# A change to a kernel

A Trainium2 kernel in raw Bass. Each change is traced through the code before it is run; then its result is given, and at the end why.

## The inputs

The reference program's inputs, by name, type and shape:

~~~text
L0_attn_x: float32 [16, 256, 128]
L0_attn_w: float32 [384, 128]
L0_attn_w_out: float32 [128, 128]
L0_ffn_Wqkv: float32 [6, 128, 3072]
L0_ffn_q_scale: float32 [6, 64]
L0_ffn_k_scale: float32 [6, 64]
L0_ffn_Wo: float32 [6, 1024, 128]
L0_ffn_ln_g: float32 [6, 128]
L0_ffn_ln_b: float32 [6, 128]
L0_ffn_W1: float32 [6, 128, 682]
L0_ffn_b1: float32 [6, 682]
L0_ffn_W2: float32 [6, 341, 128]
L0_ffn_b2: float32 [6, 128]
~~~

## The kernel

This version passes the check below. Parts that the changes do not touch are left out, as marked.

~~~python
from contextlib import ExitStack
import numpy as np
import concourse.bass as bass
from concourse import mybir
from concourse.alu_op_type import AluOpType as ALU
F32 = mybir.dt.float32
F32R = mybir.dt.float32r
BF16 = mybir.dt.bfloat16
I32 = mybir.dt.int32
ACT = mybir.ActivationFunctionType
AX = mybir.AxisListType
P = 128
NB, T, D = 16, 256, 128
NT = T // P
DEPTH, HEADS, DH, WIN = 6, 16, 64, 32
INNER = HEADS * DH
FF = int(D * 4 * 2 / 3)
FFB = [(0, 128), (128, 128), (256, FF - 256)]
LH = 8
EPS_LN, EPS_L2SQ, EPS_K = 1e-5, 1e-24, 1e-6
RSQRT_SEED = float(0x5F3759DF)
NEWTON = 3
CUBIC = 0.375
RSQ_STEPS = 10
ROPE_RING = 3
AHEAD = 3
V_DMAS = 10
GRP = 2 * T
ORDER = {
    "pe": """
        proj.0 proj.1 tr.2' pt.3'' w1.1''' tr.3' ot.1'' pv.3'' proj.2 proj.3 tr.4' w1.2''' ot.2'' tr.5'
        proj.4 ot.3'' tr.6' w2.0''' tr.7' proj.5 proj.6 qk.0' wo.0'' qk.1' proj.7 v.0 mean.0'' pt.0' qk.2'
        v.1 v.2 var.0'' pt.1' pv.0' qk.3' v.3 ln.0'' pt.2' tr.0 pv.1' w1.0'' ot.0' tr.1 pv.2' """,
    "act": """
        xs.0 wa.1 wa.2 tr.0' qk.3'' w1.0''' tr.1' ot.0'' proj.0 proj.1 tr.2' pt.3'' w1.1''' ot.1'' tr.3'
        mk.0' proj.2 tr.4' proj.3 w1.2''' wc.2''' ot.2'' tr.5' proj.4 tr.6' ot.3'' tr.7' proj.5 proj.6 mk.1'
        qk.0' x1.0'' wc.0'' proj.7 mk.2' v.0 mean.0'' qk.1' pt.0' v.1 mk.3' qk.2' v.2 pt.1' v.3 ln.0''
        wc.1'' pt.2' wc.3''' """,
    "dve": """
        xs.0 wa.1 wa.2 pv.2'' w1.0''' sums.0 sums.1 proj.0 proj.1 w1.1''' pv.3'' proj.2 w1.2''' sums.2
        sums.3 proj.3 proj.4 w2.0''' sums.4 proj.5 qk.0' proj.6 sums.5 sums.6 x1.0'' qk.1' proj.7 mean.0''
        sums.7 qk.2' var.0'' rsqrt.0 pv.0' ln.0'' qk.3' pv.1' """,
    "pool": """
        norm.6' add.0 add.1 add.2 norm.7' add.3 add.4 norm.0 add.5 norm.1 norm.2 add.6 norm.3 norm.4 add.7
        norm.5 """,
}
def order(engine):
    for word in ORDER[engine].split():
        kind, i = word.rstrip("'").split(".")
        yield kind, int(i), word.count("'")
def fills(*kinds):
    return [(k, i) for lag in range(4) for k, i, g in order("pe") if g == lag and k in kinds]
PROJ_ORDER = fills("proj", "v")
TRB_ORDER = fills("pt", "ot")
class Count:
    def __init__(self, sem, per):
        self.sem, self.per = sem, per
    def at(self, batch, n):
        return batch * self.per + n
def build(nc, x_in, w_in, w_out_in, Wqkv, q_scale, k_scale, Wo, ln_g, ln_b, W1, b1, W2, b2,
          rotary, masks, ident_in, pick_in, gather_in, seg_in, out):
    ctx = ExitStack()
    with ctx:
# ... lines 64 to 67 left out
        def sem(name):
            return ctx.enter_context(nc.semaphore(name))
# ... lines 70 to 73 left out
        X = sb("X", [P, NB * T])
        wqkv_raw = sb("wqkv_raw", [P, 3 * INNER])
# ... lines 76 to 79 left out
        qks_raw = sb("qks_raw", [P, 2, DH])
        wqkv_hi = sb("wqkv_hi", [P, 3 * INNER], F32R)
        wqkv_lo = sb("wqkv_lo", [P, 3 * INNER], F32R)
        wo = sb("wo", [P, 8, D])
        w1 = sb("w1", [P, 2 * FF])
        w2 = sb("w2", [P, 3, D])
        vec = sb("vec", [P, 9])
        rot = sb("rot", [P, NT, 4, DH])
        rots = sb("rots", [P, NT, 4, DH])
# ... lines 89 to 100 left out
        ss = sb("ss", [P, 64 + NT])
        rsq_i = sb("rsq_i", [P, 64 + NT], I32)
        rsq_s = sb("rsq_s", [P, 64 + NT])
        rinv = sb("rinv", [P, 64 + NT])
        qT = sb("qT", [P, 8, T])
        kT = sb("kT", [P, 8, WIN + T])
        V = sb("V", [P, 4, 2, 4, 2, DH + 1])
        Vt = sb("Vt", [P, NT, 2, 4, 2, DH + 1])
# ... lines 109 to 127 left out
        rsq_x = b_c[:, 0:64 + NT]
        rsq_t = b_c[:, 128:128 + 64 + NT]
        rsq_y = b_c[:, 256:256 + 64 + NT]
        qTf = qT[:].rearrange("p a b -> p (a b)")
        kTf = kT[:].rearrange("p a b -> p (a b)")
        Vf = V[:].rearrange("p a b c d e -> p (a b c d e)")
        pick = wo[:]
        gather = ropes[:, 0:2, :].rearrange("p a b -> p (a b)").rearrange("p (m n) -> p m n", m=LH)
        la_w = gel[:].rearrange("p a b -> p (a b)").rearrange("p (m n) -> p m n", m=4)
        OTf = OT[:].rearrange("p a b -> p (a b)")
        la_x, la_q, la_kn, la_y = (qTf[:, i * 512:(i + 1) * 512] for i in range(4))
        la_k = [kTf[:, i * 512:(i + 1) * 512] for i in range(2)]
        la_v = [OTf[:, i * 512:(i + 1) * 512] for i in range(2)]
        la_qn = [OTf[:, 1024:1536], OTf[:, 1536:2048]]
        la_seg = kTf[:, 1024:1536]
        la_w_rows = w2[:]
        X1 = qn[:].rearrange("p a b -> p (a b)").rearrange("p (t c) -> p t c", c=D)
        ln_tmp = Vf[:, 0:NB * NT * D].rearrange("p (t c) -> p t c", c=D)
        ln_sq = [b[:, 0:2, :].rearrange("p a b -> p (a b)").rearrange("p (t c) -> p t c", c=D) for b in (sq, ropec)]
# ... lines 147 to 152 stand in the diff
        ln_step = sem("ln_step")
        ln_sqd = sem("ln_sqd")
        ln_tr = sem("ln_tr")
        ln_cp = sem("ln_cp")
        la_wt = sem("la_wt")
        la_wc = sem("la_wc")
        la_step = per_batch("la_step", 9)
        la_pe = per_batch("la_pe", 4)
        la_act = per_batch("la_act", 3)
        la_yc = per_batch("la_yc", 1)
        la_po = per_batch("la_po", 1)
        la_xin = per_batch("la_xin", 16)
        la_vb = per_batch("la_vb", 8)
        la_kv = per_batch("la_kv", 8)
        la_sc = per_batch("la_sc", 8)
# ... lines 168 to 177 left out
        w_hi = sem("w_hi")
        w_lo = sem("w_lo")
# ... lines 180 to 186 left out
        proj_full = per_batch("proj_full", 12)
        squared = per_batch("squared", 8)
        roped = per_batch("roped", 8)
# ... lines 190 to 215 left out
        c_xn = per_batch("c_xn", 1)
        c_gelu = per_batch("c_gelu", 3)
        c_h = per_batch("c_h", 3)
        c_x2 = per_batch("c_x2", 1)
        out_rows = out.rearrange("b (t p) c -> p (b t) c", p=P)
        vb_bank = [bank[2], bank[4], bank[5]]
        block = ctx.enter_context(nc.Block())
        LA_STEPS = NB * T // GRP
        def la_pipeline(eng, head, channels):
            for piece in head(1, 1):
                piece()
            channels(1, 1, head(2, 0), False)
            channels(2, 0, head(3, 1), True)
            with eng.Fori(1, LA_STEPS // 2 - 1) as j:
                channels(2 * j + 1, 1, head(2 * j + 2, 0), True)
# ... lines 231 to 246 stand in the diff
            for g in range(3, NB):
                body(last + g + 1, g, (0, 1, 2, 3), None, {2: DEPTH - 1, 3: DEPTH - 1})
            body(last + NB + 1, 0, (1, 2, 3), None, {2: DEPTH - 1, 3: DEPTH - 1}, end=1)
            body(last + NB + 2, 1, (2, 3), None, {2: DEPTH - 1, 3: DEPTH - 1}, end=2)
            body(last + NB + 3, 2, (3,), None, {3: DEPTH - 1})
        def is_first(layer):
# ... lines 253 to 266 stand in the diff
                        step(n - lag, conv_c[1], i)
                    continue
                if kind == "rsqrt":
                    if 0 in lags or 2 in lags:
                        step(n, 0 in lags, 2 in lags)
                elif lag in lags:
                    if kind in ("proj", "v"):
                        step(n - lag, i, layer)
                    elif kind == "ln":
                        step(n - lag, n, c_layers[lag])
                    elif kind in ("wo", "w1", "w2"):
# ... lines 278 to 283 stand in the diff
        def chunk(c):
            return (c // 2) % 2, c % 2, c // 4
        def heads8(ap):
            return ap.rearrange("p (h d) -> p h d", h=8)
        def halves(ap):
            return ap.rearrange("p (h a d) -> p h a d", h=8, a=2)
        def table(t, i):
# ... lines 291 to 296 stand in the diff
                eng.sem_inc(held, 1)
        def bank_free(eng, a, n):
            kind, i = PROJ_ORDER[n - 2]
            batch = a if n >= 2 else a - 1
            if kind == "proj":
                eng.wait_ge(roped.sem, roped.at(batch, i + 1))
            else:
# ... lines 304 to 309 stand in the diff
                sp.sem_inc(s.sem, s.per)
            sp.sem_inc(start, 1)
            for k in range(4):
                rows = slice(8 * k, 8 * k + 8)
                sp.dma_start(X1[:, rows, :], x_in.rearrange("b (t p) c -> p (b t) c", p=P)[:, rows, :]).then_inc(x_in_sem[k], 16)
            sp.dma_start(ident[:], ident_in).then_inc(const_in, 16)
            sp.dma_start(la_w_rows, w_in.rearrange("(m p) c -> p m c", p=P)).then_inc(la_const_in, 16)
            sp.dma_start(la_w[:, 3, :], w_out_in).then_inc(la_const_in, 16)
            sp.dma_start(pick, pick_in).then_inc(la_const_in, 16)
            sp.dma_start(gather, gather_in).then_inc(la_const_in, 16)
            sp.dma_start(la_seg, seg_in).then_inc(la_const_in, 16)
            sp.dma_start(rot[:], rotary).then_inc(const_in, 16)
            sp.dma_start(mask_f[:], masks).then_inc(const_in, 16)
            def load_weights(layer):
                def col(name, i, src, n=P):
                    sp.dma_start(vec_raw[0:n, i:i + 1], src).then_inc(w_in_sem, 16)
                one = slice(layer, layer + 1) if isinstance(layer, int) else bass.ds(layer, 1)
                sp.dma_start(wqkv_raw[:], Wqkv[one].rearrange("l p n -> p (l n)")).then_inc(w_in_sem, 16)
# ... lines 328 to 340 left out
                sp.dma_start(qks_raw[:, 0, :], q_scale[one].broadcast_to([P, DH])).then_inc(w_in_sem, 16)
                sp.dma_start(qks_raw[:, 1, :], k_scale[one].broadcast_to([P, DH])).then_inc(w_in_sem, 16)
            load_weights(0)
            sp.wait_ge(ln_cp, 8)
            with sp.Fori(0, NB * T // GRP) as i:
                sp.wait_ge(la_pe.sem, la_pe.at(i, 3))
                sp.dma_start(la_x, X[:, bass.ds(i * GRP, GRP)]).then_inc(la_xin.sem, 16)
            sp.wait_ge(la_out.sem, la_out.at(NB * T // GRP, 1))
# ... lines 349 to 353 left out
                sp.dma_start(xraw[0:64, :], X[0:64, place(g)]).then_inc(x_loaded.sem, 16)
                sp.dma_start(xraw[64:P, 1:T], X[64:P, bass.ds(g * T, T - 1)]).then_inc(x_loaded.sem, 16)
            def place_v(n):
                sp.wait_ge(v_copied.sem, v_copied.at(n, 4))
                sp.wait_ge(o_full.sem, o_full.at(n - 1, 4))
                for mo in range(2):
                    half = 64 * mo
                    def move(dst, pair, odd, src, tiles, rows):
                        d = V[dst:dst + rows].rearrange("p (t w) o j r c -> p t w o (j r c)", w=2)[:, tiles, pair, odd]
                        v = Vt[src:src + rows].rearrange("p t m j r c -> p t m (j r c)")
                        v = v[:, 0:1, mo] if tiles == slice(1, 2) and src == P - WIN else v[:, tiles, mo]
                        sp.dma_start(d, v).then_inc(v_placed.sem, 16)
                    both = slice(0, 2)
                    move(half, 0, 1, 0, both, 64)
                    move(half, 1, 1, 64, both, 64)
# ... lines 369 to 375 stand in the diff
                        sp.wait_ge(c_x1.sem, c_x1.at(n - 2, 1))
                    sp.dma_start(xres[:], X[:, place(wrap(g - 1))]).then_inc(xres_loaded.sem, 16)
                if has_a:
                    sp.wait_ge(xs_lo_done.sem, xs_lo_done.at(n, 1))
                    load_x(wrap(g + 1))
                if has_d:
                    sp.wait_ge(c_x2.sem, c_x2.at(n - 3, 1))
                    sp.dma_start(X[:, place(wrap(g - 3))], x2[:]).then_inc(x_stored.sem, 16)
                if has_a:
                    place_v(n)
                if end == 1:
                    sp.wait_ge(x_loaded.sem, x_loaded.at(DEPTH * NB + 1, 32))
                    sp.wait_ge(trA_full.sem, trA_full.at(DEPTH * NB, 8))
                    sp.wait_ge(x1_saved, 16)
                    sp.dma_start(X1, out_rows).then_inc(x1_back, 16)
                if end == 2:
                    for k in range(7):
                        store_out(k)
            def store_out(k):
                sp.wait_ge(fin_add, k + 1)
                rows = slice(4 * k, 4 * k + 4)
                sp.dma_start(out_rows[:, rows, :], X1[:, rows, :]).then_inc(fin_dma, 16)
            def wrap(g):
                if isinstance(g, int):
                    return g % NB
                return (g + NB) % NB
            def loads(layer):
                hold(sp, sp_held, w_lo, 3 * layer)
# ... lines 404 to 406 left out
            pipeline(sp, body, loads=loads)
            sp.wait_ge(x_stored.sem, x_stored.at(DEPTH * NB, 16))
# ... lines 409 to 411 left out
        def _(pe):
            pe.wait_ge(start, 1)
            pe.wait_ge(const_in, 3 * 16)
            def rows_to_X(first, norm_steps):
                for k in range(8):
                    pe.wait_ge(ln_step, first + norm_steps[k // 2])
                    if first or k >= 2:
                        pe.wait_ge(ln_cp, (8 if first else 0) + k - 1 if not (first and k < 2) else 8)
# ... lines 420 to 479 left out
            pe.matmul(b_sim[:], identb[:], maskb[:, 0, :].unsqueeze(1).broadcast_to([P, 8, 2 * WIN]),
                      start=True, stop=True).then_inc(sim_begun, 1)
            def a_proj(a, c, layer):
                kind, hh, t = chunk(c)
                n = PROJ_ORDER.index(("proj", c))
                if layer is not None and c in (0, 2):
                    pe.wait_ge(w_lo, 3 * layer + c // 2 + 1)
# ... lines 487 to 489 left out
                cols = slice(kind * INNER + hh * 512, kind * INNER + hh * 512 + 512)
                rows = slice(t * P, t * P + P)
                o = b_proj[n % 2][:]
                pe.matmul(o, xs_hi[:, rows], wqkv_hi[:, cols], start=True, stop=False)
                pe.matmul(o, xs_hi[:, rows], wqkv_lo[:, cols], start=False, stop=False)
                pe.matmul(o, xs_lo[:, rows], wqkv_hi[:, cols], start=False, stop=True).then_inc(proj_full.sem, 1)
            def a_v(a, i, layer):
                t, mo = i // 2, i % 2
                n = PROJ_ORDER.index(("v", i))
                if layer is not None and i == 0:
                    pe.wait_ge(w_lo, 3 * layer + 3)
                bank_free(pe, a, n)
                rows = slice(t * P, t * P + P)
# ... lines 503 to 505 left out
                pe.matmul(o, xs_hi[:, rows], wv(wqkv_hi), start=True, stop=False)
                pe.matmul(o, xs_hi[:, rows], wv(wqkv_lo), start=False, stop=False)
                pe.matmul(o, xs_lo[:, rows], wv(wqkv_hi), start=False, stop=True).then_inc(proj_full.sem, 1)
# ... lines 509 to 528 left out
            def b_pt(b, u):
                pe.wait_ge(p_ready.sem, p_ready.at(b, u + 1))
                trB_free(b, "pt", u)
# ... lines 532 to 534 left out
            def trB_free(b, kind, u):
                at = TRB_ORDER.index((kind, u))
                k, n = TRB_ORDER[at - 1]
                batch = b if at else b - 1
                if k == "pt":
# ... lines 540 to 542 left out
            def b_pv(b, u):
# ... lines 544 to 548 left out
                for j in range(4):
                    for w in range(4):
                        for slot in range(2):
                            rows = slice(64 * slot, 64 * slot + 64)
# ... lines 553 to 558 left out
            def b_ot(b, u):
                pe.wait_ge(on_done.sem, on_done.at(b, u + 1))
                trB_free(b, "ot", u)
# ... lines 562 to 575 left out
            def c_var_(c, _):
                pe.wait_ge(c_d.sem, c_d.at(c, 1))
                pe.wait_ge(c_dsq.sem, c_dsq.at(c, 1))
                for t in range(NT):
                    mm = pe.matmul(b_c[:, t:t + 1], dsq[:, t * P:(t + 1) * P], mean_w[:, 0:1], start=True, stop=True)
                mm.then_inc(c_full.sem, 1)
            def c_ln_(c, n, layer):
                pe.wait_ge(rsq_step.sem, rsq_step.at(n, RSQ_STEPS))
                for t in range(NT):
                    mm = pe.matmul(b_c[:, t * P:(t + 1) * P], rinv[:, 64 + t:65 + t].broadcast_to([P, P]), ident[:],
                                   start=True, stop=True)
                mm.then_inc(c_full.sem, 1)
            def c_w1(c, j, layer):
# ... lines 589 to 594 left out
                for part in range(2):
                    cols = slice(part * FF + f0, part * FF + f0 + n)
                    mm = pe.matmul(b_c[0:n, part * T:(part + 1) * T], w1[:, cols], xn[:], start=True, stop=True)
# ... lines 598 to 604 left out
            steps = {"proj": a_proj, "v": a_v, "tr": a_tr, "qk": b_qk,
                     "pt": b_pt, "pv": b_pv, "ot": b_ot, "wo": c_wo,
                     "mean": c_mean, "var": c_var_, "ln": c_ln_, "w1": c_w1, "w2": c_w2}
            def fin_tr_(k):
                pe.wait_ge(x_stored.sem, x_stored.at((DEPTH - 1) * NB + 2 * k + 2, 16))
                if k >= 2:
                    pe.wait_ge(fin_add, k - 1)
                else:
                    pe.wait_ge(roped.sem, roped.at(DEPTH * NB, 8))
                    pe.wait_ge(v_copied.sem, v_copied.at(DEPTH * NB, 4))
                for t in range(4):
                    i = 4 * k + t
                    mm = pe.transpose(b_proj[k % 2][:, t * P:(t + 1) * P], X[:, i * P:(i + 1) * P], ident[:])
                mm.then_inc(fin_tr, 1)
            steps["fin"] = fin_tr_
            pipeline(pe, lambda *z, **k: run_slots(steps, "pe", *z, **k))
            fin_tr_(7)
# ... lines 622 to 632 stand in the diff
                for k in range(4):
# ... lines 634 to 642 stand in the diff
            row_norm(0)
            act.wait_ge(la_wt, 1)
            act.activation(la_w[:, 0:3, :], b_sim[:, 0:3 * P].rearrange("p (m n) -> p m n", m=3), ACT.Copy).then_inc(la_wc, 1)
            def la_head(i, b):
                def exp_q():
                    act.wait_ge(la_step.sem, la_step.at(i, 2))
                    act.activation(la_q, la_q, ACT.Exp, scale=LH ** -0.5).then_inc(la_act.sem, 1)
                def exp_k():
                    act.wait_ge(la_pe.sem, la_pe.at(i, 2))
                    act.wait_ge(la_kv.sem, la_kv.at(i - 1, 1))
                    act.activation(la_k[b], bank[1][:], ACT.Exp, scale=LH ** -0.5).then_inc(la_act.sem, 1)
                def v():
                    act.wait_ge(la_pe.sem, la_pe.at(i, 3))
                    act.wait_ge(la_vb.sem, la_vb.at(i - 1, 1))
                    act.activation(la_v[b], bank[1][:], ACT.Copy).then_inc(la_act.sem, 1)
# ... lines 658 to 666 left out
            def a_xs(a, _):
                act.wait_ge(x_loaded.sem, x_loaded.at(a, 32))
                act.wait_ge(proj_full.sem, proj_full.at(a - 1, 12))
                act.activation(xs_hi[:], xraw[:], ACT.Copy).then_inc(xs_hi_done.sem, 1)
            def a_proj(a, c, layer):
                n = PROJ_ORDER.index(("proj", c))
                act.wait_ge(proj_full.sem, proj_full.at(a, n + 1))
                act.wait_ge(ss_done.sem, ss_done.at(a, c - 1) if c >= 2 else ss_done.at(a - 1, c + 7))
                act.activation(sq[:, c % 2, :], b_proj[n % 2][:], ACT.Square).then_inc(squared.sem, 1)
            def a_v(a, i, layer):
                n = PROJ_ORDER.index(("v", i))
                act.wait_ge(proj_full.sem, proj_full.at(a, n + 1))
                act.wait_ge(v_placed.sem, v_placed.at(a - 1, 16 * V_DMAS))
                act.activation(Vt[:, i // 2, i % 2, :, :, 0:DH], b_proj[n % 2][:].rearrange("p (i r c) -> p i r c", i=4, r=2),
                               ACT.Copy).then_inc(v_copied.sem, 1)
            def a_tr(a, c):
                kind, hh, t = chunk(c)
# ... lines 684 to 686 left out
                pad = WIN if kind else 0
                dst = (kT if kind else qT)[:, 4 * hh:4 * hh + 4, pad + t * P:pad + (t + 1) * P]
                act.activation(dst, b_trA[:].rearrange("p (j q) -> p j q", j=4), ACT.Copy).then_inc(trA_copied.sem, 1)
            act.wait_ge(sim_begun, 1)
            def b_mk(b, u):
                act.wait_ge(sim_shift.sem, sim_shift.at(b, u) if u else sim_shift.at(b - 1, 4))
                act.activation(heads8(b_sim[:]), mask_f[:, u // 2, :].unsqueeze(1).broadcast_to([P, 8, 2 * WIN]),
# ... lines 694 to 697 left out
            def b_pt(b, u):
                act.wait_ge(trB_full.sem, trB_full.at(b, TRB_ORDER.index(("pt", u)) + 1))
                act.wait_ge(o_full.sem, o_full.at(b, u - 1) if u >= 2 else o_full.at(b - 1, u + 3))
                act.activation(PT[:, u % 2, :], b_trB[:], ACT.Copy).then_inc(pt_copied.sem, 1)
            def b_ot(b, u):
                t, par = UNIT[u]
                act.wait_ge(trB_full.sem, trB_full.at(b, TRB_ORDER.index(("ot", u)) + 1))
# ... lines 705 to 727 left out
            steps = {"xs": a_xs, "proj": a_proj, "v": a_v, "tr": a_tr, "mk": b_mk, "qk": b_qk,
                     "pt": b_pt, "ot": b_ot, "x1": c_x1_, "mean": c_mean, "ln": c_ln_,
                     "w1": c_w1}
            def w_cs(c, layer, k):
# ... lines 732 to 734 left out
                    act.wait_ge(c_full.sem, c_full.at(c, 1))
                    act.activation(wo[:], wo_raw[:], ACT.Copy).then_inc(w_c, 1)
                elif k == 1:
                    act.wait_ge(c_xn.sem, c_xn.at(c, 1))
                    act.activation(vec[:, 0:2], vec_raw[:, 0:2], ACT.Copy).then_inc(w_c, 1)
                elif k == 2:
                    act.wait_ge(c_full.sem, c_full.at(c, 7))
                    act.activation(w1[:], w1_raw[:], ACT.Copy).then_inc(w_c, 1)
                else:
                    act.wait_ge(c_x2.sem, c_x2.at(c, 1))
                    act.activation(w2[:, 0:2, :], w2_raw[:, 0:2, :], ACT.Copy)
                    act.activation(w2[0:f2, 2, :], w2_raw[0:f2, 2, :], ACT.Copy)
                    act.activation(vec[:, 2:5], vec_raw[:, 2:5], ACT.Copy)
                    act.activation(vec[0:f2, 5:6], vec_raw[0:f2, 5:6], ACT.Copy)
                    act.activation(vec[:, 6:8], vec_raw[:, 6:8], ACT.Copy)
                    act.activation(vec[0:f2, 8:9], vec_raw[0:f2, 8:9], ACT.Copy).then_inc(w_c, 1)
# ... lines 751 to 757 stand in the diff
            def la_channels(i, b, _, __):
                for m in range(LH):
                    pool.wait_ge(la_sc.sem, la_sc.at(i, m + 1))
                    pool.wait_ge(la_ym.sem, la_ym.at(i, m - 1) if m >= 2 else la_ym.at(i - 1, m + 7))
                    pool.tensor_tensor(Pr[:, m % 2, :], PT[:, m % 2, :], la_qn[b], ALU.mult).then_inc(la_z.sem, 1)
            la_pipeline(pool, lambda i, b: [], la_channels)
            def a_add(a, c):
                pool.wait_ge(roped.sem, roped.at(a, c + 1))
                pool.wait_ge(trA_full.sem, trA_full.at(a - 1, c + 1))
                pool.tensor_tensor(qn[:, c, :], ropec[:, c % ROPE_RING, :], ropes[:, c % ROPE_RING, :],
                                   ALU.add).then_inc(rope_sum.sem, 1)
            def a_norm(a, c):
                pool.wait_ge(rsq_step.sem, rsq_step.at(a, RSQ_STEPS))
                pool.wait_ge(rope_sum.sem, rope_sum.at(a, c + 1))
# ... lines 772 to 778 stand in the diff
        def _(dve):
            dve.wait_ge(start, 1)
            dve.memset(mean_w[:], 1.0 / D)
            dve.memset(xraw[64:P, 0:1], 0.0)
            dve.memset(Vt[:], 1.0)
            dve.memset(xsf[64:P, 0:1], 0.0).then_inc(setup, 1)
            n_ln = [0]
            def link(ins):
                n_ln[0] += 1
                ins.then_inc(ln_step, 1)
                dve.wait_ge(ln_step, n_ln[0])
            def rsqrt(step, wait, src, seed, tmp, dst):
                step(dve.tensor_scalar(seed, src.bitcast(I32), 1, None, ALU.logical_shift_right))
                wait()
                step(dve.tensor_scalar(dst.bitcast(I32), seed, -1.0, RSQRT_SEED, ALU.mult, ALU.add))
                for _ in range(NEWTON):
                    wait()
                    step(dve.scalar_tensor_tensor(tmp, dst, -0.5, dst, ALU.mult, ALU.mult))
                    wait()
                    step(dve.tensor_tensor(tmp, tmp, src, ALU.mult))
                    wait()
                    step(dve.scalar_tensor_tensor(dst, tmp, 1.5, dst, ALU.add, ALU.mult))
            def row_norm(first):
                n = NB * NT
                s, v, r = (st[:, j, 0:n] for j in range(3))
                def tiles(k):
                    return slice(8 * k, 8 * k + 8)
                def wide(a, k):
                    return a[:, tiles(k)].unsqueeze(2).broadcast_to([P, 8, D])
                def variance(k):
                    dve.wait_ge(ln_sqd, (4 if first else 0) + k + 1)
                    link(dve.tensor_reduce(v[:, tiles(k)], ln_sq[k % 2], AX.X, ALU.add))
                for k in range(4):
                    if not first:
                        dve.wait_ge(x_in_sem[k], 16)
                    elif k == 0:
                        dve.wait_ge(la_out.sem, la_out.at(NB * T // GRP, 1))
                    link(dve.tensor_reduce(s[:, tiles(k)], X1[:, tiles(k), :], AX.X, ALU.add))
                    link(dve.tensor_scalar(s[:, tiles(k)], s[:, tiles(k)], -1.0 / D, None, ALU.mult))
                    link(dve.tensor_tensor(ln_tmp[:, tiles(k), :], X1[:, tiles(k), :], wide(s, k), ALU.add))
                    if k:
                        variance(k - 1)
                variance(3)
                link(dve.tensor_scalar(v, v, 1.0 / D, EPS_LN, ALU.mult, ALU.add))
                rsqrt(link, lambda: None, v, rsq_i[:, 0:n], s, r)
                for k in range(4):
                    link(dve.tensor_tensor(ln_tmp[:, tiles(k), :], ln_tmp[:, tiles(k), :], wide(r, k), ALU.mult))
# ... lines 826 to 843 stand in the diff
            dve.wait_ge(const_in, 3 * 16)
# ... lines 845 to 852 stand in the diff
            def la_head(i, b):
                def own(n):
                    dve.wait_ge(la_step.sem, la_step.at(i, n))
                b3 = bank[0][:].rearrange("p (h l) -> p h l", l=LH)
                def q_max():
                    dve.wait_ge(la_pe.sem, la_pe.at(i, 1))
                    dve.tensor_reduce(m64, b3, AX.X, ALU.max).then_inc(la_step.sem, 1)
                def q_shift():
                    own(1)
                    dve.wait_ge(la_pe.sem, la_pe.at(i - 1, 4))
                    dve.tensor_tensor(q3, b3, m64.unsqueeze(2).broadcast_to([P, 64, LH]), ALU.subtract).then_inc(la_step.sem, 1)
                def q_sum():
                    dve.wait_ge(la_act.sem, la_act.at(i, 1))
                    dve.tensor_reduce(s64, q3, AX.X, ALU.add).then_inc(la_step.sem, 1)
                    own(3)
                    dve.reciprocal(s64, s64).then_inc(la_step.sem, 1)
                def q_scale():
                    own(4)
                    dve.tensor_tensor(q3, q3, s64.unsqueeze(2).broadcast_to([P, 64, LH]), ALU.mult).then_inc(la_step.sem, 1)
                def k_eps():
                    dve.wait_ge(la_act.sem, la_act.at(i, 2))
                    dve.tensor_scalar(la_k[b], la_k[b], EPS_K, None, ALU.add).then_inc(la_step.sem, 1)
                def k_sums():
                    own(6)
                    dve.tensor_tensor_scan(la_kn, la_seg, la_k[b], 0.0, ALU.mult, ALU.add).then_inc(la_step.sem, 1)
# ... lines 878 to 880 left out
                def q_over_k():
# ... lines 882 to 884 left out
                    dve.tensor_tensor(la_qn[b], bank[3][:], la_kn, ALU.mult).then_inc(la_step.sem, 1)
                return [q_max, q_shift, q_sum, q_scale, k_eps, k_sums, k_recip, q_over_k]
            def la_channels(i, b, head, has_out):
                def product(m):
                    dve.wait_ge(la_vb.sem, la_vb.at(i, m + 1))
                    dve.wait_ge(la_sc.sem, la_sc.at(i, m - 1) if m >= 2 else la_sc.at(i - 1, m + 7))
                    dve.tensor_tensor(On[:, m % 2, :], vb_bank[m % 3][:], la_k[b], ALU.mult).then_inc(la_kv.sem, 1)
                product(0)
                for m in range(LH):
# ... lines 894 to 897 left out
                    dve.tensor_tensor_scan(PT[:, m % 2, :], la_seg, On[:, m % 2, :], 0.0, ALU.mult, ALU.add).then_inc(la_sc.sem, 1)
# ... lines 899 to 902 left out
            def la_residual(i):
                dve.wait_ge(la_po.sem, la_po.at(i, 1))
                rows = X1[:, bass.ds((i - 1) * 4, 4), :]
                dve.tensor_tensor(rows, rows, obank[:, 1, :].rearrange("p (t c) -> p t c", c=D), ALU.add).then_inc(la_out.sem, 1)
            la_pipeline(dve, la_head, la_channels)
            la_residual(LA_STEPS)
            row_norm(1)
            dve.wait_ge(ln_tr, 16)
            dve.memset(kT[:, :, 0:WIN], 0.0)
            dve.memset(V[0:WIN, 0, 0], 0.0)
            dve.memset(V[64:64 + WIN, 0, 0], 0.0)
            dve.memset(ss[:], 1.0).then_inc(setup, 1)
            def a_xs(a, _):
                dve.wait_ge(xs_hi_done.sem, xs_hi_done.at(a, 1))
                dve.tensor_tensor(xs_lo[:], xraw[:], xs_hi[:].bitcast(F32), ALU.subtract).then_inc(xs_lo_done.sem, 1)
# ... lines 918 to 923 stand in the diff
                raw = halves(b_proj[n % 2][:])
                dve.tensor_tensor(halves(ropec[:, c % ROPE_RING, :]), raw, table(t, 2 * kind), ALU.mult)
                dve.tensor_tensor(halves(ropes[:, c % ROPE_RING, :]), raw[:, :, ::-1, :], table(t, 2 * kind + 1),
                                  ALU.mult).then_inc(roped.sem, 1)
            def sum_squares(a, c):
                dve.wait_ge(squared.sem, squared.at(a, c + 1))
                if c == 0:
                    dve.wait_ge(rsq_step.sem, rsq_step.at(a - 1, RSQ_STEPS))
                dve.tensor_reduce(ss[:, 8 * c:8 * c + 8], heads8(sq[:, c % 2, :]), AX.X, ALU.add).then_inc(ss_done.sem, 1)
            def rsqrt_(n, has_a, has_c):
                k = [0]
                def step(ins):
                    k[0] += 1
                    ins.then_inc(rsq_step.sem, 1)
                def wait():
# ... lines 939 to 947 left out
                step(dve.tensor_scalar(rsq_x, ss[:], EPS_L2SQ, None, ALU.max))
                wait()
                step(dve.tensor_scalar(rinv[:].bitcast(I32), rsq_x.bitcast(I32), -0.5, RSQRT_SEED, ALU.mult, ALU.add))
                wait()
                step(dve.tensor_tensor(rsq_t, rsq_x, rinv[:], ALU.mult))
                wait()
                step(dve.tensor_tensor(rsq_s[:], rsq_t, rinv[:], ALU.mult))
                step(dve.tensor_tensor(rsq_y, rsq_t, rinv[:], ALU.mult))
                wait()
                step(dve.scalar_tensor_tensor(rsq_t, rsq_y, 10.0 / 3.0, rsq_s[:], ALU.subtract, ALU.mult))
                wait()
                step(dve.scalar_tensor_tensor(rinv[:], rsq_t, 5.0, rinv[:], ALU.add, ALU.mult))
                wait()
                step(dve.scalar_tensor_tensor(rsq_t, rsq_x, -0.5 * CUBIC ** 3, rinv[:], ALU.mult, ALU.mult))
                wait()
                step(dve.tensor_tensor(rsq_t, rsq_t, rinv[:], ALU.mult))
                wait()
                step(dve.scalar_tensor_tensor(rinv[:], rsq_t, 1.5 * CUBIC, rinv[:], ALU.add, ALU.mult))
                assert k[0] == RSQ_STEPS
            def b_qk(b, u):
# ... lines 968 to 971 left out
                dve.wait_ge(trB_full.sem, trB_full.at(b, TRB_ORDER.index(("pt", u - 2)) + 1) if u >= 2
                            else trB_full.at(b - 1, TRB_ORDER.index(("pt", u + 2)) + 1))
                dve.tensor_tensor(heads8(Pr[:, u % 2, :]), s3, mx[:, u % 2, :].unsqueeze(2).broadcast_to([P, 8, 2 * WIN]),
                                  ALU.subtract).then_inc(sim_shift.sem, 1)
            def b_pv(b, u):
                dve.wait_ge(o_full.sem, o_full.at(b, u + 1))
                o4 = obank[:, :, 0:4 * 65].rearrange("p s (j c) -> p s j c", j=4)
                dve.reciprocal(rs[:], o4[:, :, :, DH]).then_inc(rs_done.sem, 1)
                dve.wait_ge(rs_done.sem, rs_done.at(b, u + 1))
                dve.wait_ge(trB_full.sem, trB_full.at(b, TRB_ORDER.index(("ot", u - 2)) + 1) if u >= 2
                            else trB_full.at(b - 1, TRB_ORDER.index(("ot", u + 2)) + 1))
                dve.tensor_tensor(On[:, u % 2, :].rearrange("p (j s c) -> p s j c", j=4, s=2), o4[:, :, :, 0:DH],
                                  rs[:].unsqueeze(3).broadcast_to([P, 2, 4, DH]), ALU.mult).then_inc(on_done.sem, 1)
            def c_x1_(c, _):
# ... lines 986 to 988 left out
                dve.tensor_tensor(x1[:], b_c[:, 0:T], xres[:], ALU.add).then_inc(c_x1.sem, 1)
            def c_mean(c, _):
                dve.wait_ge(c_full.sem, c_full.at(c, 2))
                dve.tensor_tensor(dlt[:], xsf[:], b_c[:, 0:T], ALU.subtract).then_inc(c_d.sem, 1)
            def c_var_(c, _):
                dve.wait_ge(c_full.sem, c_full.at(c, 3))
                dve.wait_ge(rsq_step.sem, rsq_step.at(c + 1, RSQ_STEPS))
                dve.tensor_scalar(ss[:, 64:64 + NT], b_c[:, 0:NT], EPS_LN, None, ALU.add).then_inc(c_var.sem, 1)
            def c_ln_(c, n, layer):
                dve.wait_ge(c_full.sem, c_full.at(c, 4))
                dve.wait_ge(c_xn.sem, c_xn.at(c - 1, 1))
                dve.tensor_tensor(lnt[:], dlt[:], b_c[:, 0:T], ALU.mult).then_inc(c_ln.sem, 1)
            def c_w1(c, j, layer):
                f0, n = FFB[j]
                dve.wait_ge(c_gelu.sem, c_gelu.at(c, j + 1))
                dve.scalar_tensor_tensor(hm[0:n, j, :], b_c[0:n, 0:T], vec[0:n, 3 + j:4 + j], gel[0:n, j % 2, :],
                                         ALU.add, ALU.mult).then_inc(c_h.sem, 1)
            def c_w2(c, _, layer):
                dve.wait_ge(c_full.sem, c_full.at(c, 8))
                dve.wait_ge(x_stored.sem, x_stored.at(c - 1, 16))
                dve.scalar_tensor_tensor(x2[:], b_c[:, 0:T], vec[:, 2:3], x1[:], ALU.add, ALU.add).then_inc(c_x2.sem, 1)
            steps = {"xs": a_xs, "proj": a_proj, "sums": sum_squares, "rsqrt": rsqrt_, "qk": b_qk,
                     "pv": b_pv, "x1": c_x1_, "mean": c_mean,
                     "var": c_var_, "ln": c_ln_, "w1": c_w1, "w2": c_w2}
            steps["wa"] = w_a
            def fin_add_(k):
                if k == 0:
                    dve.wait_ge(x1_back, 16)
                dve.wait_ge(fin_tr, k + 1)
# ... lines 1018 to 1024 stand in the diff
LN_ALL = LN_DONE[3]
def shape_constants():
    f = np.float32
    half = np.arange(0, DH, 2, dtype=f)
    inv_freq = (f(1.0) / f(10000.0) ** (half / f(DH))).astype(f)
    t = np.arange(T, dtype=f)
    freqs = (t[:, None] * inv_freq[None, :]).astype(f)
    freqs = np.concatenate([freqs, freqs], -1).astype(np.float64)
    base = ((half + f(0.4 * DH)) / f(1.4 * DH)).astype(f)
    power = ((t - T // 2) / f(WIN // 2)).astype(f)
    scale = base[None, :].astype(np.float64) ** power[:, None].astype(np.float64)
    scale = np.concatenate([scale, scale], -1)
    sign = np.where(np.arange(DH) < DH // 2, -1.0, 1.0)[None, :]
    cos, sin = np.cos(freqs), np.sin(freqs) * sign
    tab = np.stack([cos * scale, sin * scale, cos / scale, sin / scale], 1)
    rotary = tab.reshape(NT, P, 4, DH).transpose(1, 0, 2, 3).astype(f)
# ... lines 1041 to 1057 left out
def kernel(**inputs):
# ... lines 1059 to 1062 left out
    for name, a in [(n, inputs[n]) for n in _INS] + list(shape_constants().items()):
        a = np.ascontiguousarray(a)
        arrays[name] = a
        args.append(nc.dram_tensor(name, a.shape, mybir.dt.from_np(a.dtype), kind="ExternalInput").ap())
    args.append(nc.dram_tensor("out", (NB, T, D), F32, kind="ExternalOutput").ap())
# ... lines 1068 to 1070 left out
~~~

## The check

Each version is built for the chip and then run in the instruction-level simulator with its race detector on. The run must end, and the outputs must be finite and agree with the reference within bounds. A version can fail by a data race, a semaphore race, a deadlock, NaN or inf, wrong values, a read of memory that it has not written, or a refusal by the build. The simulator fills memory that was never written with NaN and refuses most reads of bytes that still belong to an earlier tile.

## Change 1, to the kernel above

~~~diff
--- before.py
+++ after.py
@@ -147,6 +147,7 @@
         st = sb("st", [P, 4, 64])
         start = sem("start")
         const_in = sem("const_in")
+        rots_done = sem("rots_done")
         sim_begun = sem("sim_begun")
         x_in_sem = [sem(f"x_in_{k}") for k in range(4)]
         setup = sem("setup")
@@ -231,16 +232,16 @@
                 channels(2 * j + 2, 0, head(2 * j + 3, 1), True)
             channels(LA_STEPS - 1, 1, head(LA_STEPS, 0), True)
             channels(LA_STEPS, 0, [], True)
-        def pipeline(eng, body, conv_a=None, loads=None):
+        def pipeline(eng, body, loads=None):
             body(1, 0, (0,), 0, None)
             body(2, 1, (0, 1), None, None)
             body(3, 2, (0, 1, 2), None, {2: 0})
             for l in range(DEPTH - 1):
                 loads and loads(l + 1)
                 for g in range(3, NB):
-                    body(l * NB + g + 1, g, (0, 1, 2, 3), None, {2: l, 3: l})
-                conv_a and conv_a(l + 1)
-                body(l * NB + NB + 1, 0, (0, 1, 2, 3), l + 1, {2: l, 3: l})
+                    body(l * NB + g + 1, g, (0, 1, 2, 3), None, {2: l, 3: l},
+                         edge=("last", l + 1) if g == NB - 1 else None)
+                body(l * NB + NB + 1, 0, (0, 1, 2, 3), l + 1, {2: l, 3: l}, edge=("first", l + 1))
                 body(l * NB + NB + 2, 1, (0, 1, 2, 3), None, {2: l, 3: l}, (2, l + 1))
                 body(l * NB + NB + 3, 2, (0, 1, 2, 3), None, {2: l + 1, 3: l}, (3, l + 1))
             last = (DEPTH - 1) * NB
@@ -253,14 +254,12 @@
             return isinstance(layer, int) and layer == 0
         FIN_AFTER = {"pe": {"wo": (0, 1), "mean": (2, 3), "var": (4,), "ln": (5, 6)},
                      "dve": {"x1": (0, 1), "mean": (2, 3), "rsqrt": (4,), "ln": (5, 6)}}
-        def run_slots(steps, engine, n, g, lags, layer, c_layers, conv_c=None, end=0):
+        EDGE = {"act": {"last": {("proj", 7): 0, ("v", 1): 1}, "first": {("proj", 1): 2}},
+                "pool": {"last": {("add", 4): 0, ("norm", 5): 1}, "first": {("add", 2): 2}}}
+        def run_slots(steps, engine, n, g, lags, layer, c_layers, conv_c=None, end=0, edge=None):
             for kind, i, lag in order(engine):
                 step = steps.get(kind)
                 if step is None:
-                    continue
-                if kind == "wa":
-                    if layer is not None and not is_first(layer):
-                        step(layer, i)
                     continue
                 if kind == "wc":
                     if conv_c is not None and conv_c[0] == lag:
@@ -278,6 +277,10 @@
                         step(n - lag, i, c_layers[lag])
                     else:
                         step(n - lag, i)
+                if edge is not None and lag == 0 and engine in EDGE:
+                    third = EDGE[engine][edge[0]].get((kind, i))
+                    if third is not None:
+                        steps["wa"](edge[1], third)
                 if end == 2 and lag in (0, 2) and engine in FIN_AFTER:
                     for k in FIN_AFTER[engine].get(kind, ()):
                         steps["fin"](k)
@@ -291,6 +294,14 @@
             return rots[:, t, i, :].rearrange("p (a d) -> p a d", a=2).unsqueeze(1).broadcast_to([P, 8, 2, DH // 2])
         ROPE_LAST = [max(c for c in range(8) if c % ROPE_RING == r) for r in range(ROPE_RING)]
         UNIT = [(u // 2, u % 2) for u in range(4)]
+        def rotary_scaled(eng):
+            for kind in range(2):
+                sc = qks_raw[:, kind, :]
+                sw = sc.rearrange("p (a d) -> p a d", a=2)[:, ::-1, :].unsqueeze(1).broadcast_to([P, NT, 2, DH // 2])
+                ins = eng.tensor_tensor(rots[:, :, 2 * kind, :], rot[:, :, 2 * kind, :], sc.unsqueeze(1).broadcast_to([P, NT, DH]), ALU.mult)
+                ins = eng.tensor_tensor(rots[:, :, 2 * kind + 1, :].rearrange("p t (a d) -> p t a d", a=2),
+                                        rot[:, :, 2 * kind + 1, :].rearrange("p t (a d) -> p t a d", a=2), sw, ALU.mult)
+            return ins
         def hold(eng, held, s, value):
             eng.wait_ge(s, value)
             if not isinstance(value, int):
@@ -304,6 +315,7 @@
                 eng.wait_ge(v_copied.sem, v_copied.at(batch, i + 1))
         W_DMAS = 20
         W_THIRD = INNER
+        THIRD_READ = [1 + max(PROJ_ORDER.index(("proj", c)) for c in range(8) if chunk(c)[0] == kind) for kind in range(2)] + [12]
         @block.sync
         def _(sp):
             for s in counts:
@@ -369,7 +381,7 @@
                     move(half, 1, 0, WIN, both, 64)
                     move(half + WIN, 0, 0, 0, both, WIN)
                     move(half, 0, 0, P - WIN, slice(1, 2), WIN)
-            def body(n, g, lags, layer, c_layers, conv_c=None, end=0):
+            def body(n, g, lags, layer, c_layers, conv_c=None, end=0, edge=None):
                 has_a, has_b, has_c, has_d = (lag in lags for lag in (0, 1, 2, 3))
                 if has_b:
                     if has_c:
@@ -622,11 +634,9 @@
         @block.scalar
         def _(act):
             act.wait_ge(start, 1)
-            def conv_a(layer):
+            def w_a(layer, k):
                 act.wait_ge(w_in_sem, (layer + 1) * (W_DMAS * 16))
-                act.wait_ge(proj_full.sem, proj_full.at(layer * NB, 12))
-                w_a(layer, 0)
-            def w_a(layer, k):
+                act.wait_ge(proj_full.sem, proj_full.at(layer * NB, THIRD_READ[k]))
                 cols = slice(k * W_THIRD, (k + 1) * W_THIRD)
                 act.activation(wqkv_hi[:, cols], wqkv_raw[:, cols], ACT.Copy).then_inc(w_hi, 1)
             def row_norm(first):
@@ -634,9 +644,8 @@
                     act.wait_ge(ln_step, first + LN_SUB[k])
                     act.activation(ln_sq[k % 2], ln_tmp[:, 8 * k:8 * k + 8, :], ACT.Square).then_inc(ln_sqd, 1)
                 if not first:
-                    conv_a(0)
-                    w_a(0, 1)
-                    w_a(0, 2)
+                    for k in range(3):
+                        w_a(0, k)
                 for k in range(8):
                     act.wait_ge(ln_tr, (8 if first else 0) + k + 1)
                     act.activation(X[:, k * 512:(k + 1) * 512], b_proj[k % 2][:], ACT.Copy).then_inc(ln_cp, 1)
@@ -751,7 +760,7 @@
             for k in range(4):
                 w_cs(0, 0, k)
             steps.update({"wa": w_a, "wc": w_cs})
-            pipeline(act, lambda *z, **k: run_slots(steps, "act", *z, **k), conv_a)
+            pipeline(act, lambda *z, **k: run_slots(steps, "act", *z, **k))
         @block.gpsimd
         def _(pool):
             pool.wait_ge(start, 1)
@@ -772,7 +781,14 @@
                 pool.tensor_tensor(heads8(qn[:, c, :]), heads8(qn[:, c, :]),
                                    rinv[:, 8 * c:8 * c + 8].unsqueeze(2).broadcast_to([P, 8, DH]),
                                    ALU.mult).then_inc(normed.sem, 1)
-            steps = {"add": a_add, "norm": a_norm}
+            def w_a(layer, k):
+                if k == 0:
+                    pool.wait_ge(roped.sem, roped.at(layer * NB, 8))
+                    rotary_scaled(pool).then_inc(rots_done, 1)
+                cols = slice(k * W_THIRD, (k + 1) * W_THIRD)
+                pool.wait_ge(w_hi, 3 * layer + k + 1)
+                pool.tensor_tensor(wqkv_lo[:, cols], wqkv_raw[:, cols], wqkv_hi[:, cols].bitcast(F32), ALU.subtract).then_inc(w_lo, 1)
+            steps = {"wa": w_a, "add": a_add, "norm": a_norm}
             pool.wait_ge(x1_saved, 16)
             pipeline(pool, lambda *z, **k: run_slots(steps, "pool", *z, **k))
         @block.vector
@@ -826,18 +842,10 @@
             def conv_a(layer):
                 dve.wait_ge(w_in_sem, (layer + 1) * (W_DMAS * 16))
                 dve.wait_ge(roped.sem, roped.at(layer * NB, 8))
-                for kind in range(2):
-                    sc = qks_raw[:, kind, :]
-                    sw = sc.rearrange("p (a d) -> p a d", a=2)[:, ::-1, :].unsqueeze(1).broadcast_to([P, NT, 2, DH // 2])
-                    dve.tensor_tensor(rots[:, :, 2 * kind, :], rot[:, :, 2 * kind, :], sc.unsqueeze(1).broadcast_to([P, NT, DH]), ALU.mult)
-                    dve.tensor_tensor(rots[:, :, 2 * kind + 1, :].rearrange("p t (a d) -> p t a d", a=2),
-                                      rot[:, :, 2 * kind + 1, :].rearrange("p t (a d) -> p t a d", a=2), sw, ALU.mult)
-                w_a(layer, 0)
-                dve.wait_ge(w_lo, 3 * layer + 1)
+                rotary_scaled(dve)
             def w_a(layer, k):
                 cols = slice(k * W_THIRD, (k + 1) * W_THIRD)
                 dve.wait_ge(w_hi, 3 * layer + k + 1)
-                dve.wait_ge(proj_full.sem, proj_full.at(layer * NB, 12))
                 dve.tensor_tensor(wqkv_lo[:, cols], wqkv_raw[:, cols], wqkv_hi[:, cols].bitcast(F32), ALU.subtract).then_inc(w_lo, 1)
             row_norm(0)
             assert n_ln[0] == LN_ALL
@@ -845,8 +853,8 @@
             dve.tensor_copy(identb[:], ident[:])
             dve.tensor_copy(maskb[:], mask_f[:]).then_inc(setup, 1)
             conv_a(0)
-            w_a(0, 1)
-            w_a(0, 2)
+            for k in range(3):
+                w_a(0, k)
             dve.wait_ge(la_wc, 1)
             q3 = la_q.rearrange("p (h l) -> p h l", l=LH)
             m64, s64 = st[:, 0, :], st[:, 1, :]
@@ -918,6 +926,8 @@
             def a_proj(a, c, layer):
                 kind, hh, t = chunk(c)
                 n = PROJ_ORDER.index(("proj", c))
+                if c == 0 and layer is not None and not is_first(layer):
+                    dve.wait_ge(rots_done, layer)
                 dve.wait_ge(squared.sem, squared.at(a, c + 1))
                 dve.wait_ge(rope_sum.sem, rope_sum.at(a, c - ROPE_RING + 1) if c >= ROPE_RING
                             else rope_sum.at(a - 1, ROPE_LAST[c] + 1))
@@ -1018,7 +1028,7 @@
                 rows = X1[:, 4 * k:4 * k + 4, :]
                 dve.tensor_tensor(rows, rows, b_proj[k % 2][:].rearrange("p (t c) -> p t c", c=D), ALU.add).then_inc(fin_add, 1)
             steps["fin"] = fin_add_
-            pipeline(dve, lambda *z, **k: run_slots(steps, "dve", *z, **k), conv_a)
+            pipeline(dve, lambda *z, **k: run_slots(steps, "dve", *z, **k))
             fin_add_(7)
 LN_SUB = [3, 6, 10, 14]
 LN_DONE = [16 + 1 + (2 + 3 * NEWTON) + k + 1 for k in range(4)]
~~~

### Trace

1. Hunks in order.
 - A new semaphore, `rots_done`.
 - `pipeline` loses `conv_a` and passes `edge=("last", l + 1)` at g = 15 and `edge=("first", l + 1)` at the next body.
 - `run_slots` loses the special case for kind `"wa"`. It gains table `EDGE` and a call `steps["wa"](edge[1], third)`.
 - `rotary_scaled(eng)` becomes shared (`rots`, `rot`, `qks_raw`); `THIRD_READ` is added.
 - `body` on sync takes `edge`.
 - act: `w_a` absorbs `conv_a`, waiting on `w_in_sem` and `proj_full` at `THIRD_READ[k]`. The start-up calls become a loop over k.
 - pool: a new `w_a` writes `rots` and `wqkv_lo`, and increments `rots_done` and `w_lo`.
 - dve: `conv_a` no longer calls `w_a` or waits on `w_lo`. `w_a` loses a `proj_full` wait. `a_proj` waits on `rots_done`. `conv_a` leaves the pipeline call.

2. `THIRD_READ`. All `proj` and `v` words in the PE order have lag 0, so `PROJ_ORDER` is proj.0..7, v.0..3. `chunk(c)` gives kind 0 for c = 0, 1, 4, 5 and kind 1 for c = 2, 3, 6, 7. The list is therefore [6, 8, 12]. Third 0 is last read by proj.5 (count 6), third 1 by proj.7 (count 8), third 2 by v.3 (count 12). The overwrites of `wqkv_hi` are covered by `act.wait_ge(proj_full.sem, proj_full.at(layer * NB, THIRD_READ[k]))`. The overwrites of `wqkv_lo` follow through the `w_hi` wait.

3. Start-up, layer 0. act runs `w_a(0, 0..2)`. `proj_full.at(0, 6)` is met by the initial `sp.sem_inc(s.sem, s.per)` of 12, and `w_in_sem` must reach 1 * 20 * 16 = 320, which `load_weights(0)` supplies. `w_hi` ends at 3. dve runs `conv_a(0)` and three `w_a`, so `w_lo` ends at 3.
 The removed `dve.wait_ge(w_lo, 3 * layer + 1)` ordered the dve writes of `rots` before dve's later reads. In body 1 the reader waits on `squared`, which follows act, `proj_full`, and the PE's `pe.wait_ge(w_lo, ...)` of 1. That chain carries the order.

4. The removed `"wa"` case in `run_slots`. The old lines were `if kind == "wa":`, `if layer is not None and not is_first(layer): step(layer, i)`, then `continue`. Do the slot words still exist? The first hunk starts at line 147 on both sides, so nothing above it changed. `ORDER["act"]` still begins `xs.0 wa.1 wa.2`, and so does `ORDER["dve"]`. Both engines still hold a step of that name: `steps.update({"wa": w_a, "wc": w_cs})` on act and `steps["wa"] = w_a` on dve. So `steps.get(kind)` is not None and the word is not skipped.

5. Where does the word fall now? It is not `"wc"`, not `"rsqrt"`; then `elif lag in lags:` with lag 0, which is in `(0,)` of body 1. It is not proj, v, ln, wo, w1 or w2, so it reaches the final `else: step(n - lag, i)`. That call is `w_a(1, 1)` in body n = 1, with the batch number taken as the layer. The argument count fits, so tracing raises no error.

6. act in body 1. After `xs.0` it issues `w_a(1, 1)`, whose first line is `act.wait_ge(w_in_sem, (layer + 1) * (W_DMAS * 16))`, that is 2 * 320 = 640. The count is 320. The next 320 come from `loads(1)` on sync, which `pipeline` calls only after sync's bodies 1, 2 and 3.

7. Can sync reach `loads(1)`? In sync's body 1, `has_a` holds. It waits on `xs_lo_done.at(1, 1)`, which dve's `xs.0` supplies, then calls `place_v(1)`. That begins `sp.wait_ge(v_copied.sem, v_copied.at(n, 4))` with n = 1. `v_copied` is incremented by act's `a_v`, which stands after `wa.1` in act's own stream. act waits for sync and sync waits for act: a closed cycle.

8. dve in body 1, independently. `w_a(1, 1)` there waits `dve.wait_ge(w_hi, 3 * layer + k + 1)` = 5. `w_hi` is 3 and only act raises it, so dve stops too. PE may run proj.0 and proj.1, then proj.2 needs `roped` from dve through `bank_free`. pool stops at add.0 on `roped`. No engine can move. Each wait sits in its engine's instruction stream, so later words cannot pass it.

9. Would middle bodies matter? Every body with lag 0 would repeat the stray call, n = 2 asking for 960 and so on, but body 1 is never left.

10. The intended edge path, briefly. In "last", pool calls `w_a(layer, 0)` after add.4 and waits for `roped` 8 of the same batch. dve's proj.7 needs `rope_sum` 5, which add.4 provides, so this wait alone closes no cycle. Third 2 in "first" comes after add.2, and the PE's v.0 waits for it at `w_lo` 3 * layer + 3; the words before it do not need v.0.

11. The operand `qks_raw` on pool. `rotary_scaled(pool)` runs after only the `roped` wait; the `w_hi` wait, which carries `w_in_sem`, comes afterwards. The removed dve code waited on `w_in_sem` first. act's `w_in_sem` wait in "last" follows its proj.7, so it need not precede `roped` 8. Could later x loads on sync's queue imply that the weight loads landed? The Trainium skill's DMA page says completion is not FIFO per issuing engine, so their place in the queue alone does not show it. No printed wait on `w_in_sem` orders the `qks_raw` load before the pool read. Lines 404 to 406 are left out. This is a possible second fault, first met at body 16.

12. Weighing. The stray `wa` words stop act and dve in body 1 on every schedule, with sync waiting on act. The `qks_raw` read lies fifteen bodies later and is never reached. The forecast is a deadlock: act waiting for `w_in_sem` 640, dve for `w_hi` 5, and sync for `v_copied` of batch 1.

Verdict before the run: it deadlocks (chance of passing: 3 in 100).

### Result

The version deadlocked.

~~~text
DeadlockException: Deadlock detected!
simulate(): machine quiescent with 42 timeline(s) still parked — deadlock:
  core 0 I-164: parked on SemWait { wait: SyncWait { sync_type: semaphore, id: 151, ant_name: Some("v_copied"), wait_mode: sem_ge_imm, wait_value: Some(8), wait_reg: None }, receive_overhead_ns: 0 }
  core 0 I-2660: parked on SemWait { wait: SyncWait { sync_type: semaphore, id: 146, ant_name: Some("roped"), wait_mode: sem_ge_imm, wait_value: Some(9), wait_reg: None }, receive_overhead_ns: 29 }
~~~

## Trying a fix

Steps 4 to 8 found this fault: the stray `wa.1 wa.2` slots. `v_copied` 8 is `at(1, 4)` in `place_v(1)`; `roped` 9 is `at(1, 1)`, awaited by both `bank_free` and `a_add`. `EDGE` replaces those slots, so they go. Step 11's `qks_raw` read gets its `w_in_sem` wait back.

~~~diff
--- before.py
+++ after.py
@@ -33,10 +33,10 @@
         v.1 v.2 var.0'' pt.1' pv.0' qk.3' v.3 ln.0'' pt.2' tr.0 pv.1' w1.0'' ot.0' tr.1 pv.2' """,
     "act": """
-        xs.0 wa.1 wa.2 tr.0' qk.3'' w1.0''' tr.1' ot.0'' proj.0 proj.1 tr.2' pt.3'' w1.1''' ot.1'' tr.3'
+        xs.0 tr.0' qk.3'' w1.0''' tr.1' ot.0'' proj.0 proj.1 tr.2' pt.3'' w1.1''' ot.1'' tr.3'
         mk.0' proj.2 tr.4' proj.3 w1.2''' wc.2''' ot.2'' tr.5' proj.4 tr.6' ot.3'' tr.7' proj.5 proj.6 mk.1'
         qk.0' x1.0'' wc.0'' proj.7 mk.2' v.0 mean.0'' qk.1' pt.0' v.1 mk.3' qk.2' v.2 pt.1' v.3 ln.0''
         wc.1'' pt.2' wc.3''' """,
     "dve": """
-        xs.0 wa.1 wa.2 pv.2'' w1.0''' sums.0 sums.1 proj.0 proj.1 w1.1''' pv.3'' proj.2 w1.2''' sums.2
+        xs.0 pv.2'' w1.0''' sums.0 sums.1 proj.0 proj.1 w1.1''' pv.3'' proj.2 w1.2''' sums.2
         sums.3 proj.3 proj.4 w2.0''' sums.4 proj.5 qk.0' proj.6 sums.5 sums.6 x1.0'' qk.1' proj.7 mean.0''
         sums.7 qk.2' var.0'' rsqrt.0 pv.0' ln.0'' qk.3' pv.1' """,
@@ -785,4 +785,5 @@
                 if k == 0:
                     pool.wait_ge(roped.sem, roped.at(layer * NB, 8))
+                    pool.wait_ge(w_in_sem, (layer + 1) * (W_DMAS * 16))
                     rotary_scaled(pool).then_inc(rots_done, 1)
                 cols = slice(k * W_THIRD, (k + 1) * W_THIRD)
~~~

Without the stray words, act and dve leave body 1, and only `EDGE` calls `w_a` after start-up. The new pool wait adds no cycle: sync issues those loads before body 4, and the next layer's loads wait for `w_lo`, which pool raises afterwards. Counts `w_hi`, `w_lo` and `rots_done` advance by 3, 3 and 1 per layer. The risk left is an ordering at the layer edge that the deadlock hid, or one in left-out lines. A pass is likely. Chance of passing: 87 in 100.

The patched version passed the check.

The run confirms that the deadlock is gone; the patched version was not run on a chip. The patch cures it and gives up no part of the change. Moving the `w_hi` wait ahead of `rotary_scaled(pool)` would also order the `qks_raw` read after its load. "Before body 4" holds for layer 1 alone: `loads(l + 1)` stands before body `l * NB + 4`.

## Why change 1 failed

The deciding rule comes from the code: each engine runs its stream in order, and these waits are circular. Before the change, the guard in `run_slots` let the slot words act only in bodies with a later layer's number, whose loads sync had already issued. A chip would hang too (not run), since the Trainium skill's page on debugging hangs names unsatisfiable semaphore waits as a cause.

The trace in hindsight. The forecast was right. Steps 4 and 5 decided it, and steps 6 to 8 recount correctly. The two parked waits printed agree with step 7 and with the `roped` stalls in step 8; the act and dve waits are not printed.

Step 11 rests partly on left-out lines. The patched version adds pool's wait on `w_in_sem` ahead of `rotary_scaled(pool)`, which orders the `qks_raw` read after its load. Its pass does not show whether the version without that wait would have failed.

To carry over. When a guard for one kind of word is deleted from a table-driven schedule, look for words of that kind left in every engine's order and for a step still registered under that name, then compute what the stray call waits for in the first body.
